# A change to a kernel

A Trainium2 kernel in raw Bass. Each change is traced through the code before it is run; then its result is given, and at the end why.

## The inputs

From the reference program:

~~~python
kernel_name = 'mk_perceiver_d1_seqx_r4_77a807'
~~~

The reference program's inputs, by name, type and shape:

~~~text
x: float32 [64, 32, 256]
ctx_768: float32 [64, 257, 192]
mask_1x1xSxS2_bk0: bool [1, 1, 32, 257]
L0_xattn_ln_gamma: float32 [256]
L0_xattn_ln_beta: float32 [256]
L0_xattn_Wq: float32 [256, 1024]
L0_xattn_Wkv: float32 [192, 2048]
L0_xattn_Wo: float32 [1024, 256]
L0_xattn_bo: float32 [256]
L0_attn_ln_gamma: float32 [256]
L0_attn_ln_beta: float32 [256]
L0_attn_W_qkv: float32 [256, 768]
L0_attn_b_qkv: float32 [768]
L0_attn_W_proj: float32 [256, 256]
L0_attn_b_proj: float32 [256]
L0_ffn_W_r: float32 [256, 256]
L0_ffn_W_k: float32 [256, 256]
L0_ffn_W_v: float32 [256, 256]
L0_ffn_mu_r: float32 [256]
L0_ffn_mu_k: float32 [256]
~~~

## The kernel

This version passes the check below. Parts that the changes do not touch are left out, as marked.

~~~python
from contextlib import ExitStack
import concourse.bass as bass
from concourse import mybir
ALU = mybir.AluOpType
ACT = mybir.ActivationFunctionType
AX = mybir.AxisListType
F32 = mybir.dt.float32
F32R = mybir.dt.float32r
I32 = mybir.dt.int32
U8 = mybir.dt.uint8
P = 128
NB, NQ, DM = 64, 32, 256
NK, DC = 257, 192
NKF = 256
NH, DH = 16, 64
SH, SD = 16, 16
GB = 8
NG = NB // GB
TOK = GB * NQ
XT_TILES = TOK // P
HT = 4
NT = NH // HT
NPAIR = NH // 2
NCTX = 4
EPS = 1e-5
BIG = 3.0e38
MASKED = 1.0e30
EXP_MAX = -87.0
RSQRT_SEED = float(0x5F3759DF)
NEWTON = 3
QK = [job for p in range(0, NPAIR, 2) for job in (("main", p), ("main", p + 1), ("tail", p))]
STEPS = [
    "CT XB OT0 S0 A0 R1 N1 P0 OT1 S1 A1 S2 R0 OT2 P1 A2 N0 S3 OT3 A3 AC A4".split(),
    "CT WO0 S0 R1 N1 P0 S1 WO1 S2 R0 P1 B0 N0 S3 B1 AC B2".split(),
    "CT B3 B4 S0 R1 T2 N1 P0 XT S1 S2 R0 QT P1 N0 X1 Q0 S3 AC KT".split(),
    "CT KM0 S0 R1 VR N1 P0 KM1 S1 SC0 S2 E0 R0 Q1 P1 KM2 N0 S3 KM3 SC1 AC SM0 E1 W0".split(),
    "CT SM1 W1 S0 R1 Q2 N1 P0 S1 PT0 S2 R0 P1 PT1 N0 S3 AC PV".split(),
    "CT S0 R1 Q3 N1 P0 T4 S1 S2 R0 PJ P1 C0 N0 S3 C1 AC C2".split(),
    "CT C3 C4 T3 S0 R1 M0 N1 P0 M1 S1 S2 R0 FR P1 LV0 N0 EZ S3 FK KA AC".split(),
    "LV1 S0 R1 SG N1 P0 S1 FV YO S2 R0 P1 N0 S3 AC".split(),
    "R1 N1 K0 P0 K1 K2 P1 K3 K4 K5 AC K6 LT K7 CT K8 K9 K10 K11".split(),
]
FLOW = [name for step in STEPS for name in step]
AUX = ["CT0"]
for j, step in enumerate(STEPS[:GB]):
    AUX += [f"CT{j + 1}" if name == "CT" else name for name in step if name in ("CT", "LV0", "LV1")]
AUX.append("LT")
PRE = [name for name in FLOW if name in ("XT", "Q0", "Q1", "Q2", "Q3")]
POST = [name for name in FLOW if name in (
    "OT0", "OT1", "OT2", "OT3", "WO0", "WO1", "T2", "QT", "KT", "VR", "SC0", "SC1", "PT0", "PT1", "PV", "T4",
    "PJ", "T3", "FR", "FK", "FV")]
FOR_PRE = PRE + ["A0", "A1", "A2", "A3", "A4"] + [f"K{n}" for n in range(len(QK))]
CORE = ("CT", "S0", "S1", "S2", "S3", "R0", "R1", "N0", "N1", "P0", "P1", "AC", "LV0", "LV1", "LT")
ON_DVE = ("OT1", "OT3", "P0")
LN_LINKS = 5 + 3 * NEWTON
def perceiver_layer(nc, x, ctx_in, mask, g1, be1, Wq, Wkv, Wo, bo, g2, be2, Wqkv, bqkv, Wproj, bproj,
                    Wr, Wk, Wv, mur, muk, out):
    with ExitStack() as es:
        def sb(name, shape, dt=F32):
            return es.enter_context(nc.sbuf_tensor(name, shape, dt))
        def sem(name):
            return es.enter_context(nc.semaphore(name))
        def psum(name):
            return es.enter_context(nc.psum_tensor(name, [P, 512], F32))
        wq = sb("wq", [P, 2, NH * DH])
        nwk = sb("nwk", [P, NH, P])
        nwkt = sb("nwkt", [P, NPAIR, P])
        wvn = sb("wvn", [P, NH * DH])
        wvb = sb("wvb", [P, NPAIR, P])
        wo = sb("wo", [P, NPAIR, DM])
# ... lines 71 to 76 left out
        G1, B1, G2, B2, MUR, MUK, MUR1, MUK1 = range(8)
# ... lines 78 to 88 left out
        left_h = sb("left_h", [P, 2, NB], F32R)
        left_l = sb("left_l", [P, 2, NB], F32R)
        leftr = sb("leftr", [P, 2, 16, GB])
        cx_in = [sb(f"cx_in{r}", [P, 2, 256]) for r in range(NCTX)]
        cT_h = [sb(f"cT_h{r}", [P, 2, NK + 1], F32R) for r in range(2)]
        cT_l = [sb(f"cT_l{r}", [P, 2, NK + 1], F32R) for r in range(2)]
        qk_h = sb("qk_h", [P, GB, NH * NQ], F32R)
        qk_l = sb("qk_l", [P, GB, NH * NQ], F32R)
        qk_t = sb("qk_t", [P, GB, NH * NQ], F32R)
        sm = sb("sm", [P, 2, NK])
        nmx = sb("nmx", [P, 2, NT])
        ssum = sb("ssum", [P, 2, NT])
        rsum = sb("rsum", [P, 2, NT])
        pr = [sb(f"pr{r}", [P, NT, NK]) for r in range(2)]
        prT = sb("prT", [P, 2, NH * NQ])
        lastp = sb("lastp", [P, NT, GB])
        spread = sb("spread", [P, GB, NQ])
        lv = sb("lv", [P, NH, DH])
        acm = sb("acm", [P, NH, TOK])
        act_ = sb("act_", [P, NPAIR, TOK])
        xn = sb("xn", [P, 2, DM])
        xnT = sb("xnT", [P, 2, TOK])
        qT = sb("qT", [P, NPAIR, TOK])
        xb = sb("xb", [P, 2, DM])
        x1 = sb("x1", [P, 2, DM])
        x2 = x1
        hn = sb("hn", [P, 2, DM])
        hT = sb("hT", [P, 2, TOK])
        q2T = sb("q2T", [P, 2, TOK])
        kT2 = hn
        kM = sb("kM", [P, 2, 8, P])
# ... lines 120 to 142 left out
        score = [psum("score0"), psum("score1")]
        probT, ac_main, ac_tail, aux, pre, post = (psum(n) for n in ("probT", "ac_main", "ac_tail", "aux", "pre", "post"))
        qk_bank = [score[0], score[1], pre]
        banks = [score[0], score[1], probT, ac_main, ac_tail, aux, pre, post]
        consts_made, ident_made, zeroed = sem("consts_made"), sem("ident_made"), sem("zeroed")
        weights_in, staged_in, mask_in, small_in = sem("weights_in"), sem("staged_in"), sem("mask_in"), sem("small_in")
        setup_full, setup_copied, left_upper = sem("setup_full"), sem("setup_copied"), sem("left_upper")
        waits_passed = sem("waits_passed")
        x_in, xres_in, stored = sem("x_in"), sem("xres_in"), sem("stored")
        ctx_loaded = [sem(f"ctx_loaded{r}") for r in range(NCTX)]
        left_ready, col_ready = sem("left_ready"), sem("col_ready")
        aux_full, aux_free = sem("aux_full"), sem("aux_free")
        pre_full, pre_free = sem("pre_full"), sem("pre_free")
        post_full, post_free = sem("post_full"), sem("post_free")
        qk_full, qk_upper, qk_split, ctx_upper, kM_ready = (sem(n) for n in ("qk_full", "qk_upper", "qk_split", "ctx_upper", "kM_ready"))
        scores_done, scores_masked, exp_done = sem("scores_done"), sem("scores_masked"), sem("exp_done")
        recip_done, probs_ready, lastp_ready = sem("recip_done"), sem("probs_ready"), sem("lastp_ready")
        probT_full, probT_copied = sem("probT_full"), sem("probT_copied")
        ac_done, acm_copied, act_copied = sem("ac_done"), sem("acm_copied"), sem("act_copied")
        ln_link = [sem(f"ln_link{n}") for n in range(3)]
        ln_ready = [sem(f"ln_ready{n}") for n in range(3)]
        xb_ready, x1b_ready, smx_ready = sem("xb_ready"), sem("x1b_ready"), sem("smx_ready")
        sexp_done, ssum_done, srecip_done, p2_ready = sem("sexp_done"), sem("ssum_done"), sem("srecip_done"), sem("p2_ready")
        half_mixed, mixed = sem("half_mixed"), sem("mixed")
        ka_ready, er_exp, er_one, r_ready = sem("ka_ready"), sem("er_exp"), sem("er_one"), sem("r_ready")
        y_ready = sem("y_ready")
        x_rows = x.rearrange("b n c -> (b n) c")
        out_rows = out.rearrange("b n c -> (b n) c")
        def token_rows(t, g):
            return t[bass.ds(g * TOK, TOK), :].rearrange("(a p) c -> p a c", p=P)
        def after(eng, s, value):
            if isinstance(value, int) and value <= 0:
                return
            eng.wait_ge(s, value)
        def alone(eng):
            eng.sem_inc(waits_passed)
        def nth(jobs, name, g):
            return g * len(jobs) + jobs.index(name) + 1
        def groups(eng, group):
            group(0, True, False)
            group(1, True, True)
            with eng.Fori(2, NG - 1) as g:
                group(g, True, True)
            group(NG - 1, False, True)
        def group_jobs(g, has_pre, has_post):
            for j, step in enumerate(STEPS):
                for name in step:
                    if name in CORE:
                        if not (j == 0 and name in ("R1", "N1", "P0", "P1", "AC")) and not (j == GB and name == "CT" and not has_pre):
                            yield j, name, g
                    elif name in FOR_PRE:
                        if has_pre:
                            yield j, name, g + 1
                    elif has_post:
                        yield j, name, g - 1
        def next_sequence(g, j):
            return g * GB + j + 1 if j < GB else (g + 1) * GB
        def next_context(g, j):
            return (f"CT{j + 1}", g) if j < GB - 1 else ("CT0", g + 1)
        def closing_jobs():
            for name in FLOW:
                if name not in CORE and name not in FOR_PRE:
                    yield name
        es.enter_context(nc.allow_non_contiguous_dma(reason="per-channel vectors, one element to a partition"))
        block = es.enter_context(nc.Block())
        N_WEIGHTS, N_STAGED, N_SMALL, N_SETUP, N_ZEROED = 7, 7, 9, 9, 5
        @block.sync
        def _(sp):
            def load_ctx(b, slot):
                rows = ctx_in[bass.ds(b, 1), 0:NKF, :].rearrange("o (k p) c -> p (o k) c", p=P)
                sp.dma_start(cx_in[slot][:, :, 0:DC], rows).then_inc(ctx_loaded[slot], 16)
                sp.dma_start(cx_in[slot][:, :, DC:256], rows[:, :, P:DC]).then_inc(ctx_loaded[slot], 16)
            def column(v):
                return v.rearrange("(k p) -> p k", p=P)
            sp.dma_start(xn[:], token_rows(x_rows, 0)).then_inc(x_in, 16)
            sp.dma_start(wk_main, Wkv[0:P, 0:NH * DH]).then_inc(staged_in, 16)
            sp.dma_start(wk_tail, Wkv[P:DC, 0:NH * DH]).then_inc(staged_in, 16)
            sp.dma_start(left_in[:, 0:DC], ctx_in[:, NKF, :]).then_inc(staged_in, 16)
            sp.dma_start(left_in[:, DC:256], ctx_in[:, NKF, P:DC]).then_inc(staged_in, 16)
            for n, w in enumerate((Wr, Wk, Wv)):
                sp.dma_start(ffn_in[n], w.rearrange("(k p) c -> p k c", p=P)).then_inc(staged_in, 16)
            for n, v in ((G1, g1), (B1, be1), (G2, g2), (B2, be2), (MUR, mur), (MUK, muk)):
                sp.dma_start(cols[:, n, :], column(v)).then_inc(small_in, 16)
            sp.dma_start(bcol[:], column(bqkv)).then_inc(small_in, 16)
# ... lines 227 to 242 left out
            def store(g):
                sp.wait_ge(y_ready, g + 1)
                sp.dma_start(token_rows(out_rows, g), yo[:]).then_inc(stored, 16)
            def load_residual(g):
                after(sp, y_ready, g)
                sp.dma_start(xb[:], token_rows(x_rows, g)).then_inc(xres_in, 16)
            def group(g, has_pre, has_post):
                if has_pre:
                    sp.wait_ge(pre_full, nth(PRE, "XT", g))
                    sp.dma_start(xn[:], token_rows(x_rows, g + 1)).then_inc(x_in, 16)
                if has_post:
                    load_residual(g - 1)
                for j in range(GB if has_pre else GB - NCTX):
                    sp.wait_ge(ac_done, g * GB + j + 1)
                    load_ctx(g * GB + j + NCTX, j % NCTX)
                if has_post:
                    store(g - 1)
# ... lines 260 to 264 left out
        def _(pool):
# ... lines 266 to 278 left out
            def columns(b, name):
                after(pool, scores_done, (b - 1) * NT)
                alone(pool)
                r = int(name[2]) % 2
                pool.tensor_copy(cT_h[r][:, :, NKF], left_h[:, :, bass.ds(b, 1)].rearrange("p k o -> p (k o)"))
                pool.tensor_copy(cT_l[r][:, :, NKF], left_l[:, :, bass.ds(b, 1)].rearrange("p k o -> p (k o)")).then_inc(col_ready, 1)
            def normalise(g, j, half):
                pool.wait_ge(recip_done, 2 * (g * GB + j) + half + 1)
                alone(pool)
                for t in (2 * half, 2 * half + 1):
                    p = pr[j % 2][:, t, :]
                    last = pool.tensor_scalar(p, p, rsum[:, j % 2, t:t + 1], poison[:, 0:1], ALU.mult, ALU.mult)
                last.then_inc(probs_ready, 1)
                if half == 1:
                    if j == 0:
                        after(pool, aux_full, g * len(AUX))
                    pool.wait_ge(probs_ready, 2 * (g * GB + j) + 2)
                    alone(pool)
                    pool.tensor_copy(lastp[:, :, j], pr[j % 2][:, :, NKF]).then_inc(lastp_ready, 1)
            def job(name, g):
                if name == "XB":
                    pool.wait_ge(xres_in, 16 * (g + 1))
                    for a in range(2):
                        last = pool.tensor_tensor(xb[:, a, :], xb[:, a, :], bo_row[:], ALU.add)
                    last.then_inc(xb_ready, 1)
                elif name == "X1":
                    pool.wait_ge(post_free, nth(POST, "WO1", g))
                    for a in range(2):
                        last = pool.tensor_tensor(xb[:, a, :], x1[:, a, :], bp_row[:], ALU.add)
                    last.then_inc(x1b_ready, 1)
                elif name in ("W0", "W1"):
                    a = int(name[1])
                    pool.wait_ge(srecip_done, 2 * g + a + 1)
                    pool.tensor_tensor(sc[:, a], sc[:, a], rs2[:, a, :].unsqueeze(2).broadcast_to([P, SH, NQ]),
                                       ALU.mult).then_inc(p2_ready, 1)
                elif name == "KA":
                    pool.wait_ge(post_free, nth(POST, "FK", g))
                    pool.tensor_tensor(ka, kr, kr, ALU.mult).then_inc(ka_ready, 1)
                elif name == "YO":
                    pool.wait_ge(post_free, nth(POST, "FV", g))
                    after(pool, stored, 16 * g)
                    pool.tensor_tensor(yo[:], er, x2[:], ALU.add).then_inc(y_ready, 1)
            def group(g, has_pre, has_post):
                after(pool, aux_full, g * len(AUX))
                alone(pool)
                pool.tensor_copy(leftr[:], left[:, :, bass.ds(g * GB, GB)].unsqueeze(2).broadcast_to([P, 2, 16, GB])).then_inc(left_ready, 1)
                for j, name, own in group_jobs(g, has_pre, has_post):
                    if name == "CT":
                        columns(next_sequence(g, j), next_context(g, j)[0])
                    elif name in ("N0", "N1"):
                        half = int(name[1])
                        normalise(g, j - half, half)
                    else:
                        job(name, own)
            pool.wait_ge(setup_copied, N_SETUP)
            pool.wait_ge(consts_made, 7)
            pool.wait_ge(weights_in, 16 * N_WEIGHTS)
            columns(0, "CT0")
            groups(pool, group)
            for name in closing_jobs():
                job(name, NG - 1)
        @block.tensor
        def _(pe):
            pe.wait_ge(ident_made, 2)
            pe.wait_ge(staged_in, 16 * N_STAGED)
            pe.transpose(banks[0][:, 0:NB], left_in[:, 0:P], ident[0:NB, 0:NB])
            pe.transpose(banks[0][:, NB:2 * NB], left_in[:, P:256], ident[0:NB, 0:NB]).then_inc(setup_full, 1)
            for n in range(4):
                for i in range(2):
                    pair = slice((2 * n + i) * P, (2 * n + i + 1) * P)
                    pe.transpose(banks[1 + n][:, i * DC:i * DC + P], wk_main[:, pair], ident[:])
                    last = pe.transpose(banks[1 + n][:, i * DC + P:(i + 1) * DC], wk_tail[:, pair], ident[0:64, 0:64])
                last.then_inc(setup_full, 1)
            for n in range(3):
# ... lines 353 to 361 left out
            def transposes(bank, src):
                for a in range(2):
                    for k in range(2):
                        last = pe.transpose(bank[:, k * TOK + a * P:k * TOK + (a + 1) * P], src[:, a, k * P:(k + 1) * P], ident[:])
                return last
# ... lines 367 to 380 left out
            def qk_job(n, g):
                bank = qk_bank[n % 3]
                if n == 0:
                    after(pe, scores_masked, g * GB * NT)
                    pe.wait_ge(pre_free, nth(PRE, "Q3", g))
                if n >= 3:
                    pe.wait_ge(qk_split, g * len(QK) + n - 2)
# ... lines 388 to 395 left out
            def aux_job(name, g):
                after(pe, aux_free, nth(AUX, name, g) - 1)
                if name[:2] == "CT":
                    j = int(name[2])
                    pe.wait_ge(ctx_loaded[j % NCTX], g * 32 * (GB // NCTX) + 32 * (j // NCTX + 1))
                    for m in range(2):
                        for k in range(2):
# ... lines 403 to 410 left out
                else:
                    pe.wait_ge(lastp_ready, (g + 1) * GB)
                    last = pe.transpose(aux[0:NT * GB, 0:P], lastp[:].rearrange("p t b -> p (t b)"), ident[:])
                last.then_inc(aux_full, 1)
            def scores(g, j, t):
                n = j * NT + t
                if n == 0:
                    pe.wait_ge(qk_split, (g + 1) * len(QK))
                elif n >= 2:
                    pe.wait_ge(scores_masked, g * GB * NT + n - 1)
                if t == 0:
                    pe.wait_ge(aux_free, nth(AUX, f"CT{j}", g))
                    pe.wait_ge(col_ready, g * GB + j + 1)
                tile = slice(t * P, (t + 1) * P)
                c_h, c_l = cT_h[j % 2], cT_l[j % 2]
                products = [(qk_h, c_h[:, 0]), (qk_h, c_l[:, 0]), (qk_l, c_h[:, 0]), (qk_t, c_h[:, 1]), (qk_t, c_l[:, 1])]
                for i, (q, c) in enumerate(products):
                    last = pe.matmul(score[t % 2][:, 0:NK + 1], q[:, j, tile], c, start=(i == 0), stop=(i == len(products) - 1))
                last.then_inc(scores_done, 1)
            def prob_transposes(g, j, half):
                n = 2 * (g * GB + j) + half
                pe.wait_ge(probs_ready, n + 1)
                after(pe, probT_copied, n)
                for m in range(2):
                    for i in range(2):
                        last = pe.transpose(probT[:, m * 256 + i * P:m * 256 + (i + 1) * P],
                                            pr[j % 2][:, 2 * half + i, m * P:(m + 1) * P], ident[:])
                last.then_inc(probT_full, 1)
            def weigh(g, j):
                pe.wait_ge(probT_copied, 2 * (g * GB + j) + 2)
                after(pe, acm_copied, g * GB + j)
                after(pe, act_copied, g * GB + j)
                c = cx_in[j % NCTX]
                for m in range(2):
                    pe.matmul(ac_main[:], c[:, m, 0:P], prT[:, m, :], start=(m == 0), stop=(m == 1))
                    by_pair = prT[:, m, :].rearrange("p (n r q) -> p n r q", r=2, q=NQ)
                    for r in range(2):
                        last = pe.matmul(ac_tail[r * 64:r * 64 + 64, 0:TOK], c[:, m, P:DC], by_pair[:, :, r, :],
                                         start=(m == 0), stop=(m == 1))
                last.then_inc(ac_done, 1)
            def post_job(name, g):
                if name not in POST:
                    return
                after(pe, post_free, nth(POST, name, g) - 1)
                if name[:2] == "SC":
                    pe.wait_ge(kM_ready, 4 * g + 2 * int(name[2]) + 2)
                if name[:2] == "OT":
                    n = int(name[2])
                    if n == 0:
                        pe.wait_ge(acm_copied, (g + 1) * GB)
                        pe.wait_ge(act_copied, (g + 1) * GB)
                        pe.wait_ge(aux_free, (g + 1) * len(AUX))
                    for i in range(2):
                        p, half = 2 * n + i, slice(i * TOK, (i + 1) * TOK)
                        for r in range(2):
                            pe.matmul(post[r * 64:r * 64 + 64, half], wvn[:, (2 * p + r) * DH:(2 * p + r + 1) * DH],
                                      acm[:, 2 * p + r, :], start=True, stop=False)
                        pe.matmul(post[:, half], wvb[:, p, :], act_[:, p, :], start=False, stop=False)
                        last = pe.matmul(post[:, half], lv[:, 2 * p:2 * p + 2, :].rearrange("p h d -> p (h d)"),
                                         spread[:].rearrange("p b q -> p (b q)"), start=False, stop=True)
# ... lines 471 to 539 left out
                last.then_inc(post_full, 1)
            def group(g, has_pre, has_post):
                for j, name, own in group_jobs(g, has_pre, has_post):
                    if name == "CT":
# ... lines 544 to 567 left out
        def _(act):
            act.wait_ge(setup_full, 1)
            act.activation(left[:].rearrange("p k b -> p (k b)"), banks[0][:, 0:2 * NB], ACT.Copy)
            act.activation(left_h[:].rearrange("p k b -> p (k b)"), banks[0][:, 0:2 * NB], ACT.Copy).then_inc(left_upper, 1)
            for n, w in enumerate((wrT, wkT, wvT)):
                act.wait_ge(setup_full, 6 + n)
                act.activation(w[:].rearrange("p k d -> p (k d)"), banks[5 + n][:], ACT.Copy).then_inc(setup_copied, 1)
            act.wait_ge(small_in, 16 * N_SMALL)
            def pre_job(name, g):
                act.wait_ge(pre_full, nth(PRE, name, g))
                if name == "XT":
                    for k in range(2):
                        last = act.activation(xnT[:, k, :], pre[:, k * TOK:(k + 1) * TOK], ACT.Identity,
                                              bias=cols[:, B1, k:k + 1], scale=cols[:, G1, k:k + 1])
                else:
                    n = int(name[1])
                    last = act.activation(qT[:, 2 * n:2 * n + 2, :].rearrange("p n t -> p (n t)"), pre[:], ACT.Copy)
                last.then_inc(pre_free, 1)
            def qk_copy(n, g):
# ... lines 587 to 589 left out
                if kind == "main":
                    dst = qk_h[:, :, 2 * p * NQ:(2 * p + 2) * NQ].rearrange("p b (i q) -> p b i q", q=NQ)
                    act.activation(dst, src, ACT.Copy).then_inc(qk_upper, 1)
                else:
                    for r in range(2):
                        rows = slice(r * 64, r * 64 + 64)
                        dst = qk_t[rows, :, 2 * p * NQ:(2 * p + 4) * NQ].rearrange("p b (i r q) -> p b i r q", r=2, q=NQ)[:, :, :, r]
                        last = act.activation(dst, src[rows], ACT.Copy)
                    last.then_inc(qk_upper, 1)
            def context(b, name, g):
                act.wait_ge(aux_full, nth(AUX, name, g))
                after(act, scores_done, (b - 1) * NT)
                r = int(name[2]) % 2
                act.activation(cT_h[r][:, :, 0:NKF], aux[:].rearrange("p (k m) -> p k m", k=2), ACT.Copy).then_inc(ctx_upper, 1)
            def exponent(g, j, t):
                act.wait_ge(scores_masked, g * GB * NT + j * NT + t + 1)
                if t == 0:
                    after(act, probT_full, 2 * (g * GB + j - 1))
                    after(act, lastp_ready, g * GB + j - 1)
                act.activation(pr[j % 2][:, t, :], sm[:, t % 2, :], ACT.Exp, bias=nmx[:, j % 2, t:t + 1], scale=-1.0,
                               accum_out=ssum[:, j % 2, t:t + 1]).then_inc(exp_done, 1)
            def prob_copy(g, j, half):
                act.wait_ge(probT_full, 2 * (g * GB + j) + half + 1)
                if half == 0:
                    after(act, ac_done, g * GB + j)
                act.activation(prT[:, :, half * 256:(half + 1) * 256], probT[:].rearrange("p (m c) -> p m c", m=2),
                               ACT.Copy).then_inc(probT_copied, 1)
            def weighed(g, j):
                act.wait_ge(ac_done, g * GB + j + 1)
                act.activation(acm[:, :, j * NQ:(j + 1) * NQ], ac_main[:].rearrange("p (h q) -> p h q", q=NQ),
                               ACT.Copy).then_inc(acm_copied, 1)
            def post_job(name, g):
                if name in ON_DVE or name not in ("OT0", "OT1", "OT2", "OT3", "T2", "QT", "KT", "E0", "E1", "PT0", "PT1", "PV", "T4", "T3", "FK", "EZ"):
                    return
                if name in ("E0", "E1"):
                    a = int(name[1])
                    act.wait_ge(post_free, nth(POST, f"SC{a}", g))
                    act.activation(sc[:, a], sc[:, a], ACT.Exp, scale=float(SD) ** -0.5).then_inc(sexp_done, 1)
                    return
                if name == "EZ":
                    act.wait_ge(post_free, nth(POST, "FR", g))
                    act.activation(er, er, ACT.Exp, scale=-1.0).then_inc(er_exp, 1)
                    return
                act.wait_ge(post_full, nth(POST, name, g))
                if name[:2] == "OT":
                    n = int(name[2])
                    last = act.activation(qT[:, 2 * n:2 * n + 2, :].rearrange("p n t -> p (n t)"), post[:], ACT.Copy)
                elif name == "T2":
                    for k in range(2):
                        last = act.activation(hT[:, k, :], post[:, k * TOK:(k + 1) * TOK], ACT.Identity,
                                              bias=cols[:, B2, k:k + 1], scale=cols[:, G2, k:k + 1])
                elif name == "QT":
                    for k in range(2):
                        last = act.activation(q2T[:, k, :], post[:, k * TOK:(k + 1) * TOK], ACT.Identity, bias=bcol[:, k:k + 1])
                elif name == "KT":
                    for k in range(2):
                        last = act.activation(kT2[:, k, :], post[:, k * TOK:(k + 1) * TOK], ACT.Identity, bias=bcol[:, 2 + k:3 + k])
                elif name[:2] == "PT":
                    last = act.activation(p2T[:, int(name[2])].rearrange("p c q -> p (c q)"), post[:], ACT.Copy)
                elif name == "PV":
                    last = act.activation(cv[:].rearrange("p a c -> p (a c)"), post[:], ACT.Copy)
                elif name == "T4":
                    for k in range(2):
                        last = act.activation(cvT[:, k, :], post[:, k * TOK:(k + 1) * TOK], ACT.Identity, bias=bcol[:, 4 + k:5 + k])
                elif name == "T3":
                    last = act.activation(x3T[:, :, :, 1:NQ + 1], post[:].rearrange("p (k b q) -> p k b q", k=2, q=NQ), ACT.Copy)
                elif name == "FK":
                    after(act, ka_ready, g)
                    last = act.activation(kr.rearrange("p k t -> p (k t)"), post[:], ACT.Relu)
                last.then_inc(post_free, 1)
            def group(g, has_pre, has_post):
                for j, name, own in group_jobs(g, has_pre, has_post):
                    if name == "CT":
                        context(next_sequence(g, j), *next_context(g, j))
                    elif name in ("S0", "S1", "S2", "S3"):
                        exponent(g, j, int(name[1]))
                    elif name in ("P0", "P1"):
                        if name not in ON_DVE:
                            prob_copy(g, j - 1, int(name[1]))
                    elif name == "AC":
                        weighed(g, j - 1)
                    elif name in PRE:
                        pre_job(name, own)
                    elif name[0] == "K" and name in FOR_PRE:
                        qk_copy(int(name[1:]), own)
                    elif name not in CORE:
                        post_job(name, own)
            for name in PRE:
                pre_job(name, 0)
            for n in range(len(QK)):
                qk_copy(n, 0)
            context(0, "CT0", 0)
            groups(act, group)
            for name in closing_jobs():
                post_job(name, NG - 1)
        @block.vector
        def _(dve):
# ... lines 687 to 698 left out
            dve.tensor_tensor(left_l[:].rearrange("p k b -> p (k b)"), banks[0][:, 0:2 * NB],
                              left_h[:].rearrange("p k b -> p (k b)"), ALU.subtract).then_inc(setup_copied, 1)
            dve.wait_ge(zeroed, 2)
            for n in range(4):
# ... lines 703 to 711 left out
                def linked(i):
                    dve.wait_ge(ln_link[n], g * LN_LINKS + i)
# ... lines 714 to 742 left out
            def norm_input(stage, g):
                if stage == 0:
                    dve.wait_ge(x_in, 16 * (g + 1))
                layer_norm(0, stage, g, xn, xn, 1.0 + EPS, EPS * EPS)
            def qk_lower(n, g):
# ... lines 748 to 750 left out
                if kind == "main":
                    upper, dst = (t[:, :, 2 * p * NQ:(2 * p + 2) * NQ].rearrange("p b (i q) -> p b i q", q=NQ) for t in (qk_h, qk_l))
                    dve.tensor_tensor(dst, src, upper, ALU.subtract).then_inc(qk_split, 1)
                else:
                    heads = qk_t[:, :, 2 * p * NQ:(2 * p + 4) * NQ].rearrange("p b (i r q) -> p b i r q", r=2, q=NQ)
# ... lines 756 to 759 left out
            def ctx_lower(b, name, g):
                dve.wait_ge(ctx_upper, b + 1)
                r = int(name[2]) % 2
                dve.tensor_tensor(cT_l[r][:, :, 0:NKF], aux[:].rearrange("p (k m) -> p k m", k=2),
                                  cT_h[r][:, :, 0:NKF], ALU.subtract).then_inc(aux_free, 1)
            def mask_scores(g, j, t):
                n = g * GB * NT + j * NT + t
                dve.wait_ge(scores_done, n + 1)
                after(dve, exp_done, n - 1)
                alone(dve)
                dve.tensor_tensor_reduce(sm[:, t % 2, :], score[t % 2][:, 0:NK], mbias[:], DH ** -0.5, BIG,
                                         ALU.add, ALU.min, nmx[:, j % 2, t:t + 1]).then_inc(scores_masked, 1)
            def reciprocals(g, j, half):
                dve.wait_ge(exp_done, g * GB * NT + j * NT + 2 * half + 2)
                s = slice(2 * half, 2 * half + 2)
                dve.reciprocal(rsum[:, j % 2, s], ssum[:, j % 2, s]).then_inc(recip_done, 1)
            def prob_copy(g, j, half):
                dve.wait_ge(probT_full, 2 * (g * GB + j) + half + 1)
                if half == 0:
                    after(dve, ac_done, g * GB + j)
                dve.tensor_copy(prT[:, :, half * 256:(half + 1) * 256], probT[:].rearrange("p (m c) -> p m c", m=2)).then_inc(probT_copied, 1)
            def weighed(g, j):
                dve.wait_ge(ac_done, g * GB + j + 1)
                dve.tensor_copy(act_[:, :, j * NQ:(j + 1) * NQ],
                                ac_tail[:, 0:TOK].rearrange("p (n q) -> p n q", q=NQ)).then_inc(act_copied, 1)
            def aux_job(name, g):
                if name[:2] == "LV":
                    n = int(name[2])
                    dve.wait_ge(aux_full, nth(AUX, name, g))
                    keep = leftm[:, 2 * n:2 * n + 2].rearrange("p t r -> p (t r)").unsqueeze(2).broadcast_to([P, 8, DH])
                    dve.tensor_tensor(lv[:, 8 * n:8 * n + 8, :], aux[:].rearrange("p (h d) -> p h d", d=DH), keep,
                                      ALU.mult).then_inc(aux_free, 1)
                elif name == "LT":
                    dve.wait_ge(aux_full, nth(AUX, name, g))
                    for r in range(4):
                        own = aux[0:NQ, r * NQ:(r + 1) * NQ].unsqueeze(1).broadcast_to([NQ, GB, NQ])
# ... lines 796 to 798 left out
            def post_job(name, g):
                if name[:2] == "OT" and name in ON_DVE:
                    n = int(name[2])
                    dve.wait_ge(post_full, nth(POST, name, g))
                    dve.tensor_copy(qT[:, 2 * n:2 * n + 2, :].rearrange("p n t -> p (n t)"), post[:]).then_inc(post_free, 1)
                elif name in ("WO0", "WO1"):
                    a = int(name[2])
                    dve.wait_ge(post_full, nth(POST, name, g))
                    dve.wait_ge(xb_ready, g + 1)
                    after(dve, y_ready, g)
                    dve.tensor_tensor(x1[:, a, :], post[:, 0:DM], xb[:, a, :], ALU.add).then_inc(post_free, 1)
                elif name[0] == "B":
                    if name == "B0":
                        dve.wait_ge(post_free, nth(POST, "WO1", g))
                    layer_norm(1, int(name[1]), g, x1, hn, 1.0 + EPS, EPS * EPS)
                elif name[:2] == "KM":
                    a, c = divmod(int(name[2]), 2)
                    if name == "KM0":
                        dve.wait_ge(post_free, nth(POST, "KT", g))
                    if name == "KM2":
                        dve.wait_ge(post_full, nth(POST, "SC0", g))
                    dve.tensor_tensor(kM[:, c], kT2[:, c, a * P:(a + 1) * P].unsqueeze(1).broadcast_to([P, 8, P]),
                                      headm[:].unsqueeze(2).broadcast_to([P, 8, P]), ALU.mult).then_inc(kM_ready, 1)
                elif name[:2] == "SC":
                    a = int(name[2])
                    dve.wait_ge(post_full, nth(POST, name, g))
                    rows = post[:].rearrange("p (h k) -> p h k", k=NQ)
                    dve.tensor_reduce(smx[:, a, :], rows, AX.X, ALU.max).then_inc(smx_ready, 1)
                    dve.wait_ge(smx_ready, 2 * g + a + 1)
                    dve.tensor_tensor(sc[:, a], rows, smx[:, a, :].unsqueeze(2).broadcast_to([P, SH, NQ]),
                                      ALU.subtract).then_inc(post_free, 1)
                elif name[:2] == "SM":
                    a = int(name[2])
# ... lines 832 to 837 left out
                elif name == "VR":
                    dve.wait_ge(post_full, nth(POST, name, g))
                    for r in range(4):
                        rows = slice(r * NQ, (r + 1) * NQ)
# ... lines 842 to 844 left out
                elif name == "PJ":
                    dve.wait_ge(post_full, nth(POST, name, g))
                    dve.wait_ge(x1b_ready, g + 1)
                    dve.tensor_tensor(x2[:].rearrange("p a c -> p (a c)"), post[:], xb[:].rearrange("p a c -> p (a c)"),
                                      ALU.add).then_inc(post_free, 1)
                elif name[0] == "C":
                    if name == "C0":
                        dve.wait_ge(post_free, nth(POST, "PJ", g))
                    layer_norm(2, int(name[1]), g, x2, hn, 1.0, EPS)
                elif name == "M0":
                    dve.wait_ge(post_free, nth(POST, "T3", g))
                    for s, (mu, mu1) in enumerate(((MUR, MUR1), (MUK, MUK1))):
                        for k in range(2):
# ... lines 858 to 869 left out
                elif name == "FR":
                    dve.wait_ge(post_full, nth(POST, name, g))
                    after(dve, y_ready, g)
                    dve.tensor_scalar(er.rearrange("p a c -> p (a c)"), post[:], EXP_MAX, None, ALU.max).then_inc(post_free, 1)
                elif name == "SG":
# ... lines 875 to 877 left out
                    dve.reciprocal(er, er).then_inc(r_ready, 1)
                elif name == "FV":
                    dve.wait_ge(post_full, nth(POST, name, g))
                    dve.wait_ge(r_ready, g + 1)
                    dve.tensor_tensor(er.rearrange("p a c -> p (a c)"), post[:], er.rearrange("p a c -> p (a c)"),
                                      ALU.mult).then_inc(post_free, 1)
            def group(g, has_pre, has_post):
                for j, name, own in group_jobs(g, has_pre, has_post):
                    if name == "CT":
                        ctx_lower(next_sequence(g, j), *next_context(g, j))
                    elif name in ("S0", "S1", "S2", "S3"):
                        mask_scores(g, j, int(name[1]))
                    elif name in ("R0", "R1"):
                        half = int(name[1])
                        reciprocals(g, j - half, half)
                    elif name in ("P0", "P1"):
                        if name in ON_DVE:
                            prob_copy(g, j - 1, int(name[1]))
                    elif name == "AC":
                        weighed(g, j - 1)
                    elif name in ("LV0", "LV1", "LT"):
                        aux_job(name, g)
                    elif name in FOR_PRE:
                        if name[0] == "A":
                            norm_input(int(name[1]), own)
                        elif name[0] == "K":
                            qk_lower(int(name[1:]), own)
                    elif name not in CORE:
                        post_job(name, own)
            dve.wait_ge(small_in, 16 * N_SMALL)
            dve.tensor_scalar(cols[:, MUR1:MUK1 + 1, :], cols[:, MUR:MUK + 1, :], -1.0, 1.0, ALU.mult, ALU.add).then_inc(consts_made, 1)
            dve.wait_ge(consts_made, 7)
            for stage in range(5):
# ... lines 911 to 917 left out
_INS = ["x", "ctx_768", "mask_1x1xSxS2_bk0", "L0_xattn_ln_gamma", "L0_xattn_ln_beta", "L0_xattn_Wq", "L0_xattn_Wkv",
        "L0_xattn_Wo", "L0_xattn_bo", "L0_attn_ln_gamma", "L0_attn_ln_beta", "L0_attn_W_qkv", "L0_attn_b_qkv",
        "L0_attn_W_proj", "L0_attn_b_proj", "L0_ffn_W_r", "L0_ffn_W_k", "L0_ffn_W_v", "L0_ffn_mu_r", "L0_ffn_mu_k"]
_OUTS = [((NB, NQ, DM), "float32")]
def kernel(**inputs):
# ... lines 923 to 928 left out
    for name in _INS:
        a = _np.ascontiguousarray(inputs[name])
        arrays[f"in_{name}_dram"] = a
        args.append(nc.dram_tensor(f"in_{name}_dram", a.shape, _mybir.dt.from_np(a.dtype), kind="ExternalInput").ap())
    for i, (shape, dtype) in enumerate(_OUTS):
        dt = _mybir.dt.from_np(_np.dtype(dtype))
        args.append(nc.dram_tensor(f"out_{i}_dram", shape, dt, kind="ExternalOutput").ap())
# ... lines 936 to 939 left out
~~~

## The check

Each version is built for the chip and then run in the instruction-level simulator with its race detector on. The run must end, and the outputs must be finite and agree with the reference within bounds. A version can fail by a data race, a semaphore race, a deadlock, NaN or inf, wrong values, a read of memory that it has not written, or a refusal by the build. The simulator fills memory that was never written with NaN and refuses most reads of bytes that still belong to an earlier tile.

## Change 1, to the kernel above

~~~diff
--- before.py
+++ after.py
@@ -30,15 +30,15 @@
 NEWTON = 3
 QK = [job for p in range(0, NPAIR, 2) for job in (("main", p), ("main", p + 1), ("tail", p))]
 STEPS = [
-    "CT XB OT0 S0 A0 R1 N1 P0 OT1 S1 A1 S2 R0 OT2 P1 A2 N0 S3 OT3 A3 AC A4".split(),
-    "CT WO0 S0 R1 N1 P0 S1 WO1 S2 R0 P1 B0 N0 S3 B1 AC B2".split(),
-    "CT B3 B4 S0 R1 T2 N1 P0 XT S1 S2 R0 QT P1 N0 X1 Q0 S3 AC KT".split(),
-    "CT KM0 S0 R1 VR N1 P0 KM1 S1 SC0 S2 E0 R0 Q1 P1 KM2 N0 S3 KM3 SC1 AC SM0 E1 W0".split(),
-    "CT SM1 W1 S0 R1 Q2 N1 P0 S1 PT0 S2 R0 P1 PT1 N0 S3 AC PV".split(),
-    "CT S0 R1 Q3 N1 P0 T4 S1 S2 R0 PJ P1 C0 N0 S3 C1 AC C2".split(),
-    "CT C3 C4 T3 S0 R1 M0 N1 P0 M1 S1 S2 R0 FR P1 LV0 N0 EZ S3 FK KA AC".split(),
-    "LV1 S0 R1 SG N1 P0 S1 FV YO S2 R0 P1 N0 S3 AC".split(),
-    "R1 N1 K0 P0 K1 K2 P1 K3 K4 K5 AC K6 LT K7 CT K8 K9 K10 K11".split(),
+    "CT XB OT0 S0 A0 R1 N1 P0 L0 OT1 S1 CU CL A1 S2 R0 OT2 P1 L1 A2 N0 S3 OT3 A3 AC A4".split(),
+    "CT WO0 S0 R1 N1 P0 L0 S1 CU CL WO1 S2 R0 P1 L1 B0 N0 S3 B1 AC B2".split(),
+    "CT B3 B4 S0 R1 T2 N1 P0 L0 XT S1 CU CL S2 R0 QT P1 L1 N0 X1 Q0 S3 AC KT".split(),
+    "CT KM0 S0 R1 VR N1 P0 L0 KM1 S1 CU CL SC0 S2 E0 R0 Q1 P1 L1 KM2 N0 S3 KM3 SC1 AC SM0 E1 W0".split(),
+    "CT SM1 W1 S0 R1 Q2 N1 P0 L0 S1 CU CL PT0 S2 R0 P1 L1 PT1 N0 S3 AC PV".split(),
+    "CT S0 R1 Q3 N1 P0 L0 T4 S1 CU CL S2 R0 PJ P1 L1 C0 N0 S3 C1 AC C2".split(),
+    "CT C3 C4 T3 S0 R1 M0 N1 P0 L0 M1 S1 CU CL S2 R0 FR P1 L1 LV0 N0 EZ S3 FK KA AC".split(),
+    "LV1 S0 R1 SG N1 P0 L0 S1 CU CL FV YO S2 R0 P1 L1 N0 S3 AC".split(),
+    "R1 N1 K0 P0 L0 K1 K2 P1 L1 K3 K4 K5 AC K6 LT K7 CT K8 K9 K10 K11".split(),
 ]
 FLOW = [name for step in STEPS for name in step]
 AUX = ["CT0"]
@@ -50,8 +50,9 @@
     "OT0", "OT1", "OT2", "OT3", "WO0", "WO1", "T2", "QT", "KT", "VR", "SC0", "SC1", "PT0", "PT1", "PV", "T4",
     "PJ", "T3", "FR", "FK", "FV")]
 FOR_PRE = PRE + ["A0", "A1", "A2", "A3", "A4"] + [f"K{n}" for n in range(len(QK))]
-CORE = ("CT", "S0", "S1", "S2", "S3", "R0", "R1", "N0", "N1", "P0", "P1", "AC", "LV0", "LV1", "LT")
-ON_DVE = ("OT1", "OT3", "P0")
+CORE = ("CU", "CL", "L0", "L1", "CT", "S0", "S1", "S2", "S3", "R0", "R1", "N0", "N1", "P0", "P1", "AC", "LV0", "LV1", "LT")
+ON_DVE = ("OT1", "OT3")
+LOWER_ON_DVE = ()
 LN_LINKS = 5 + 3 * NEWTON
 def perceiver_layer(nc, x, ctx_in, mask, g1, be1, Wq, Wkv, Wo, bo, g2, be2, Wqkv, bqkv, Wproj, bproj,
                     Wr, Wk, Wv, mur, muk, out):
@@ -101,6 +102,10 @@
         rsum = sb("rsum", [P, 2, NT])
         pr = [sb(f"pr{r}", [P, NT, NK]) for r in range(2)]
         prT = sb("prT", [P, 2, NH * NQ])
+        prT_h = sb("prT_h", [P, 2, NH * NQ], F32R)
+        prT_l = sb("prT_l", [P, 2, NH * NQ], F32R)
+        c_h = [sb(f"c_h{r}", [P, 2, P], F32R) for r in range(2)]
+        c_l = [sb(f"c_l{r}", [P, 2, P], F32R) for r in range(2)]
         lastp = sb("lastp", [P, NT, GB])
         spread = sb("spread", [P, GB, NQ])
         lv = sb("lv", [P, NH, DH])
@@ -158,6 +163,8 @@
         scores_done, scores_masked, exp_done = sem("scores_done"), sem("scores_masked"), sem("exp_done")
         recip_done, probs_ready, lastp_ready = sem("recip_done"), sem("probs_ready"), sem("lastp_ready")
         probT_full, probT_copied = sem("probT_full"), sem("probT_copied")
+        prob_upper, prob_lower = sem("prob_upper"), sem("prob_lower")
+        c_upper, c_lower = sem("c_upper"), sem("c_lower")
         ac_done, acm_copied, act_copied = sem("ac_done"), sem("acm_copied"), sem("act_copied")
         ln_link = [sem(f"ln_link{n}") for n in range(3)]
         ln_ready = [sem(f"ln_ready{n}") for n in range(3)]
@@ -188,7 +195,7 @@
             for j, step in enumerate(STEPS):
                 for name in step:
                     if name in CORE:
-                        if not (j == 0 and name in ("R1", "N1", "P0", "P1", "AC")) and not (j == GB and name == "CT" and not has_pre):
+                        if not (j == 0 and name in ("R1", "N1", "P0", "P1", "L0", "L1", "AC")) and not (j == GB and name == "CT" and not has_pre):
                             yield j, name, g
                     elif name in FOR_PRE:
                         if has_pre:
@@ -203,6 +210,22 @@
             for name in FLOW:
                 if name not in CORE and name not in FOR_PRE:
                     yield name
+        def context_lower(eng, g, j):
+            eng.wait_ge(c_upper, g * GB + j + 1)
+            eng.tensor_tensor(c_l[j % 2][:], cx_in[j % NCTX][:, :, 0:P], c_h[j % 2][:], ALU.subtract).then_inc(c_lower, 1)
+        def prob_lower_part(eng, g, j, half):
+            n = 2 * (g * GB + j) + half + 1
+            eng.wait_ge(probT_copied, n)
+            eng.wait_ge(prob_upper, n)
+            cut = slice(half * 256, (half + 1) * 256)
+            eng.tensor_tensor(prT_l[:, :, cut], prT[:, :, cut], prT_h[:, :, cut], ALU.subtract).then_inc(prob_lower, 1)
+        def lower_parts(eng, name, g, j, mine):
+            if not mine:
+                return
+            if name == "CL":
+                context_lower(eng, g, j)
+            else:
+                prob_lower_part(eng, g, j - 1, int(name[1]))
         es.enter_context(nc.allow_non_contiguous_dma(reason="per-channel vectors, one element to a partition"))
         block = es.enter_context(nc.Block())
         N_WEIGHTS, N_STAGED, N_SMALL, N_SETUP, N_ZEROED = 7, 7, 9, 9, 5
@@ -328,6 +351,8 @@
                     elif name in ("N0", "N1"):
                         half = int(name[1])
                         normalise(g, j - half, half)
+                    elif name in ("CL", "L0", "L1"):
+                        lower_parts(pool, name, g, j, name not in LOWER_ON_DVE)
                     else:
                         job(name, own)
             pool.wait_ge(setup_copied, N_SETUP)
@@ -431,22 +456,30 @@
                 n = 2 * (g * GB + j) + half
                 pe.wait_ge(probs_ready, n + 1)
                 after(pe, probT_copied, n)
+                after(pe, prob_upper, n)
                 for m in range(2):
                     for i in range(2):
                         last = pe.transpose(probT[:, m * 256 + i * P:m * 256 + (i + 1) * P],
                                             pr[j % 2][:, 2 * half + i, m * P:(m + 1) * P], ident[:])
                 last.then_inc(probT_full, 1)
             def weigh(g, j):
-                pe.wait_ge(probT_copied, 2 * (g * GB + j) + 2)
+                n = 2 * (g * GB + j) + 2
+                pe.wait_ge(prob_upper, n)
+                pe.wait_ge(c_lower, g * GB + j + 1)
                 after(pe, acm_copied, g * GB + j)
                 after(pe, act_copied, g * GB + j)
-                c = cx_in[j % NCTX]
                 for m in range(2):
-                    pe.matmul(ac_main[:], c[:, m, 0:P], prT[:, m, :], start=(m == 0), stop=(m == 1))
+                    pe.matmul(ac_main[:], c_h[j % 2][:, m, :], prT_h[:, m, :], start=(m == 0), stop=False)
+                    pe.matmul(ac_main[:], c_l[j % 2][:, m, :], prT_h[:, m, :], start=False, stop=False)
+                pe.wait_ge(probT_copied, n)
+                for m in range(2):
                     by_pair = prT[:, m, :].rearrange("p (n r q) -> p n r q", r=2, q=NQ)
                     for r in range(2):
-                        last = pe.matmul(ac_tail[r * 64:r * 64 + 64, 0:TOK], c[:, m, P:DC], by_pair[:, :, r, :],
-                                         start=(m == 0), stop=(m == 1))
+                        pe.matmul(ac_tail[r * 64:r * 64 + 64, 0:TOK], cx_in[j % NCTX][:, m, P:DC], by_pair[:, :, r, :],
+                                  start=(m == 0), stop=(m == 1))
+                pe.wait_ge(prob_lower, n)
+                for m in range(2):
+                    last = pe.matmul(ac_main[:], c_h[j % 2][:, m, :], prT_l[:, m, :], start=False, stop=(m == 1))
                 last.then_inc(ac_done, 1)
             def post_job(name, g):
                 if name not in POST:
@@ -612,8 +645,12 @@
                 act.wait_ge(probT_full, 2 * (g * GB + j) + half + 1)
                 if half == 0:
                     after(act, ac_done, g * GB + j)
-                act.activation(prT[:, :, half * 256:(half + 1) * 256], probT[:].rearrange("p (m c) -> p m c", m=2),
-                               ACT.Copy).then_inc(probT_copied, 1)
+                act.activation(prT_h[:, :, half * 256:(half + 1) * 256], probT[:].rearrange("p (m c) -> p m c", m=2),
+                               ACT.Copy).then_inc(prob_upper, 1)
+            def context_upper(g, j):
+                act.wait_ge(aux_full, nth(AUX, f"CT{j}", g))
+                after(act, ac_done, g * GB + j - 1)
+                act.activation(c_h[j % 2][:], cx_in[j % NCTX][:, :, 0:P], ACT.Copy).then_inc(c_upper, 1)
             def weighed(g, j):
                 act.wait_ge(ac_done, g * GB + j + 1)
                 act.activation(acm[:, :, j * NQ:(j + 1) * NQ], ac_main[:].rearrange("p (h q) -> p h q", q=NQ),
@@ -664,8 +701,9 @@
                     elif name in ("S0", "S1", "S2", "S3"):
                         exponent(g, j, int(name[1]))
                     elif name in ("P0", "P1"):
-                        if name not in ON_DVE:
-                            prob_copy(g, j - 1, int(name[1]))
+                        prob_copy(g, j - 1, int(name[1]))
+                    elif name == "CU":
+                        context_upper(g, j)
                     elif name == "AC":
                         weighed(g, j - 1)
                     elif name in PRE:
@@ -890,9 +928,10 @@
                     elif name in ("R0", "R1"):
                         half = int(name[1])
                         reciprocals(g, j - half, half)
+                    elif name in ("CL", "L0", "L1"):
+                        lower_parts(dve, name, g, j, name in LOWER_ON_DVE)
                     elif name in ("P0", "P1"):
-                        if name in ON_DVE:
-                            prob_copy(g, j - 1, int(name[1]))
+                        prob_copy(g, j - 1, int(name[1]))
                     elif name == "AC":
                         weighed(g, j - 1)
                     elif name in ("LV0", "LV1", "LT"):
~~~

### Trace

1. The diff, hunk by hunk.
   - STEPS: L0 follows P0, L1 follows P1, and "CU CL" follows S1 in steps 0 to 7.
   - CORE gains CU, CL, L0 and L1. ON_DVE loses P0, and LOWER_ON_DVE is empty.
   - New SBUF: prT_h, prT_l ([P,2,512] F32R), c_h and c_l (two [P,2,128] F32R each).
   - New semaphores: prob_upper, prob_lower, c_upper, c_lower.
   - group_jobs skips L0 and L1 at j == 0.
   - New helpers context_lower, prob_lower_part and lower_parts; the Pool calls them.
   - prob_transposes also waits on prob_upper. weigh becomes a split product over ac_main, with ac_tail still from prT.
   - ACT prob_copy now writes prT_h from probT, and context_upper writes c_h.
   - P0 and P1 now run on both ACT and DVE, for both halves.

2. Do the new names reach the wrong job? On ACT, L0, L1 and CL are in CORE, so `elif name not in CORE` drops them. On DVE, CL, L0 and L1 go to lower_parts with `mine` False, and CU is dropped by the CORE test. On the Pool, CU reaches job(), which matches no branch. AUX tests exact names, so its counts stand. PE's group is partly left out; the printed post_job returns for names outside POST.

3. Is c_h written before cx_in has arrived, or while weigh still reads it? For g=0, j=0 ACT waits aux_full >= 1, and PE's CT0 had waited ctx_loaded[0] >= 32. For j=2 it waits ac_done >= 1, so weigh of sequence 0, the last user of slot 0, is complete. For g=7, j=7 it waits ac_done >= 62, which covers sequence 61, again the same slot. c_l follows through c_upper >= g*8+j+1, so the Pool inherits both facts. Closed.

4. May the DMA overwrite cx_in while ACT or the Pool reads it? `sp.wait_ge(ac_done, g * GB + j + 1)` precedes load_ctx. That weigh waited c_lower >= g*8+j+1, which follows c_upper, so both reads have ended.

5. Are the prT, prT_h and prT_l reuses ordered? At half 0 both copies wait `after(..., ac_done, g * GB + j)`; half 1 follows on the same queue. The previous weigh waited prob_lower n, so the Pool's reads of prT and prT_h had finished, and its own matmuls end at ac_done. The Pool writes prT_l after probT_copied >= n, which carries the same fact. For sequence 0, halves give n = 1 and 2; for 63, n = 127 and 128. Each of these semaphores has one incrementing engine, so no foreign increment meets a wait.

6. Can the waits form a cycle? Weigh of sequence j-1 runs at AC of step j and needs prob_upper and probT_copied at 2*(g*8+j), prob_lower the same, and c_lower g*8+j. P1 and L1 stand before AC in each step, and CL stood in step j-1. At step 8, j-1 is 7 and L0, L1 are listed there. L0 on the Pool waits for P0, which needs N0 of the step before; L1 waits for P1, which needs N1, ahead of it on the Pool. DVE's P0 waits ac_done of the sequence before, whose L1 was a step earlier. Every wait points backward in FLOW. No cycle appears in the printed lines.

7. Is the new accumulation right? In ac_main, start is True only for c_h at m=0; five further matmuls add, and stop falls on the last. The ac_tail groups between them sit in another bank, and r=0 and r=1 write different quadrants. The Trainium skill's PSUM page says one `first_mm` clears only its bank and quadrants, so the open group survives. The output is 512 fp32, one bank. The dropped term c_l times prT_l is second order. The values hold.

8. Are the operands legal? The Pool's new tensor_tensor reads and writes SBUF only. F32R SBUF output on the Pool already occurs in columns, with left_h and cT_h. Growth is 8192 + 4096 = 12288 bytes per partition. The printed tensors already make about 175 KiB, and many allocations are left out, so a total cannot be formed; space remains a doubt.

9. How are the two readers of probT ordered? ACT: `act.wait_ge(probT_full, 2 * (g * GB + j) + half + 1)`, then an activation reading all of probT. DVE: `dve.wait_ge(probT_full, 2 * (g * GB + j) + half + 1)`, then `dve.tensor_copy(..., probT[:]...)`. For sequence 0, half 0, both pass at probT_full = 1. At half 0 both may also wait ac_done, with the same value. Does DVE wait on prob_upper? No: only PE and the Pool's prob_lower_part do. Does ACT wait on probT_copied? No. Before the change P0 was DVE's alone and P1 ACT's alone, and PE's wait on probT_copied kept the next half away.

10. Does it matter that both only read? The skill's PSUM page says that any two engines on one bank and quadrant at once raise PSUM_COLLISION, a ScalarE read with a VectorE read included, and that colliding reads mostly return wrong data. Both accesses cover all 128 partitions of the one probT bank. Elsewhere the paired readers are ordered: ctx_lower waits ctx_upper before reading aux. ac_main and ac_tail are two banks. So this pair is unordered, in both halves of all 64 sequences, and one increment releases both engines together.

11. PE is held back correctly: `after(pe, probT_copied, n)` and `after(pe, prob_upper, n)` cover both readers, so no write meets a read.

12. Weighing: synchronisation of the SBUF buffers and the counts close. The fault met first is the unordered ACT and DVE reading of the probT bank, present on its first use. The remaining doubts are whether the detector counts two reads as a bank conflict, and the 12 KiB of growth. The forecast is a PSUM bank conflict.

Verdict before the run: it fails with a data race (chance of passing: 32 in 100).

### Result

The version failed with a data race.

~~~text
PsumBankConflict: PSUM bank conflict (core 0): Activation READ(probT) and the earlier DVE READ(probT) both use PSUM bank 2, partitions 0-31, and nothing orders them: the earlier instruction is DVE instruction #93 and engine Activation is only synchronized with DVE instructions through #91.
Prior Instruction I-6254 : DVE TensorCopy wait:S[probT_full]>=1 out=[dt.float32@prT_set:[[1024, 128], [512, 2], [1, 256]]] in=[dt.float32@probT_set:[[512, 128], [1, 512]]]  update:S[probT_copied]++1
Current Instruction I-4880 : ACT Activation wait:S[probT_full]>=1 out=[dt.float32r@prT_h_set:[[1024, 128], [512, 2], [1, 256]]] in=[dt.float32@probT_set:[[512, 128], [1, 512]], 0, 1, 0] func=ActivationFunctionType.Copy  update:S[prob_upper]++1
~~~

## Trying a fix

Steps 9 and 10 found this: DVE #93 (I-6254) and Activation I-4880 both wait only `probT_full` >= 1 and read bank 2. Activation is synchronized with DVE only through #91. The repair can order each half's two reads; DVE can wait on Activation's existing `prob_upper`.

~~~diff
--- before.py
+++ after.py
@@ -814,4 +814,5 @@
             def prob_copy(g, j, half):
                 dve.wait_ge(probT_full, 2 * (g * GB + j) + half + 1)
+                dve.wait_ge(prob_upper, 2 * (g * GB + j) + half + 1)
                 if half == 0:
                     after(dve, ac_done, g * GB + j)
~~~

The DVE read now follows the Activation read of the same half, and PE's wait on `probT_copied` keeps the next Activation read behind it. The counts run from 1 to 128. Activation's P0 and P1 need only jobs earlier in FLOW, so no cycle appears. No memory is added, and the build has already placed the new tensors. A second fault behind the first, in left-out lines or in the split product, remains possible, but a pass is expected. Chance of passing: 87 in 100.

The patched version passed the check.

The run confirms that ordering the two reads clears the conflict, and that the counts and buffers hold in the simulator; the patched version was not run on a chip. The patch cures the fault. It gives up the overlap of the two reads, which the bank forbids. PE's wait on `prob_upper` in `prob_transposes` is now implied. ACT waiting on `probT_copied` would be the mirrored place. The forecast's "only jobs earlier in FLOW" omits PE's transposes of the same name.

## Why change 1 failed

The deciding rule is that any two engines on one bank and quadrant need an order, reads included. It comes from the message and the Trainium skill's PSUM page. Before the change each half had one reader, and PE's `after(pe, probT_copied, n)` separated the halves. By that page an overlap on a chip raises `PSUM_COLLISION` and colliding reads mostly return wrong data, so a chip is exposed too (not run).

The trace in hindsight. The forecast was right, and steps 9 and 10 decided it. The recount holds for the 12288 bytes of growth and for n = 127 and 128 at sequence 63. Step 6's "Every wait points backward in FLOW" is too strong: some waits are on another engine's job of the same name, as ACT's and DVE's P0 wait for PE's P0. Such a wait runs from one engine to another within that job and closes no cycle. Step 2's PE dispatch and step 8's space total rest on left-out lines. The result settles step 12's doubt, since the detector does count two reads. It also settles space: the program was built with the new buffers, and the patched version keeps them all and passes.

To carry over. When a change lets two engines access one PSUM bank and quadrant, here ScalarE and VectorE in an evacuation, check that one access is ordered after the other's completion, directly or through other waits; two reads conflict as well.
